# A change to a kernel

A Trainium2 kernel in raw Bass. Each change is traced through the code before it is run; then its result is given, and at the end why.

## The inputs

From the reference program:

~~~python
kernel_name = 'mk_audio_tower_d1_tok_audfeat1024_r4_1b0c00'
~~~

The reference program's inputs, by name, type and shape:

~~~text
x: float32 [16, 375, 256]
L0_tok_W: float32 [256, 768]
L0_tok_b: float32 [256]
L0_attn_Wi: float32 [768, 256]
L0_attn_conv_w: float32 [384, 1, 4]
L0_attn_conv_b: float32 [384]
L0_attn_Wg: float32 [768, 384]
L0_attn_bg: float32 [768]
L0_attn_forget_base: float32 [384]
L0_attn_Wo: float32 [256, 384]
L0_ffn_w1: float32 [1024, 256]
L0_ffn_b1: float32 [1024]
L0_ffn_w2: float32 [256, 1024]
L0_ffn_b2: float32 [256]
~~~

## The kernel

This version passes the check below. Parts that the changes do not touch are left out, as marked.

~~~python
from contextlib import ExitStack
import concourse.bass as bass
from concourse import mybir
ALU = mybir.AluOpType
ACT = mybir.ActivationFunctionType
F32 = mybir.dt.float32
F32R = mybir.dt.float32r
P = 128
NSEQ = 16
T_IN = 375
DIM = 256
SHIFTS = (0, 3, 6)
T = T_IN - SHIFTS[-1]
TP = T + 1
TT = 123
NT = T // TT
KX = DIM // P
HID = 384
KH = HID // P
FF = 1024
KF = FF // P
# ... lines 22 to 24 left out
NJ = len(SHIFTS) * KX
LN_EPS = 1e-5
BETA_EPS = 1e-6
GATE_C = -8.0
S_CONVW, S_CONVB, S_BG, S_BASE, S_B1 = 0, 12, 15, 21, 24
# ... lines 30 to 41 stand in the diff
BANK_E_LAST = (6, 4, 1, 2, 3, 5, 6, 4)
BANK_FFN_LAST = {-2: (2, 3, 5), -1: (7, 0, 1)}
BANK_U = (7, 0, 1)
BANK_GATE = (2, 3, 4)
GATE_ORDER = (2, 0, 1)
BANK_ATT = (5, 6, 4)
BANK_FFN = 2
def need(eng, sem, value):
    if isinstance(value, int) and value <= 0:
        return
# ... lines 52 to 57 stand in the diff
    return isinstance(i, int) and i == k
def tower(nc, xT, wtokT, wiT, wgT, woT, w1T, w2T, params, rows, out):
    with ExitStack() as ctx:
        def sb(name, shape, dt=F32):
            return ctx.enter_context(nc.sbuf_tensor(name, shape, dt))
        def sem(name):
            return ctx.enter_context(nc.semaphore(name))
        ps = ctx.enter_context(nc.psum_tensor("ps", [P, 8, 512], F32))
        tok_wh, tok_wl = sb("tok_wh", [P, NJ, DIM], F32R), sb("tok_wl", [P, NJ, DIM], F32R)
        wi_h, wi_l = sb("wi_h", [P, KX, 2 * HID], F32R), sb("wi_l", [P, KX, 2 * HID], F32R)
        wg_h, wg_l = sb("wg_h", [P, KH, 2 * HID], F32R), sb("wg_l", [P, KH, 2 * HID], F32R)
        wo_h, wo_l = sb("wo_h", [P, KH, DIM], F32R), sb("wo_l", [P, KH, DIM], F32R)
        w1_sign = sb("w1_sign", [P, KX, FF], F32R)
        w2_sign = sb("w2_sign", [P, KF, DIM], F32R)
        stage_a, stage_b = sb("stage_a", [P, 2048]), sb("stage_b", [P, 2048])
        par = sb("par", [P, S_COLS])
        row = sb("row", [P, 2, DIM])
        alpha1 = sb("alpha1", [P, KF])
        alpha2 = sb("alpha2", [P, DIM])
# ... lines 77 to 80 left out
        ones = sb("ones", [P, P])
# ... lines 82 to 98 left out
        u_h, u_l = sb("u_h", [P, KH, TP], F32R), sb("u_l", [P, KH, TP], F32R)
        x1_h, x1_l = (u[:, :, :].rearrange("p a b -> p (a b)")[:, 0:KX * T_IN].rearrange("p (a b) -> p a b", a=KX)
                      for u in (u_h, u_l))
        gate = sb("gate", [P, 2, KH, T])
        decay = sb("decay", [P, KH, T])
        beta = sb("beta", [P, KH, T])
        state = sb("state", [P, KH, T])
        y_h, y_l = sb("y_h", [P, KH, T], F32R), sb("y_l", [P, KH, T], F32R)
        g = sb("g", [P, KF, T])
        stage_c = g[:, :, :].rearrange("p a b -> p (a b)")[:, 0:KH * 2 * HID]
        g_h, g_l = sb("g_h", [P, KF, T], F32R), sb("g_l", [P, KF, T], F32R)
        in_x = [sem("in_x0"), sem("in_x1")]
        in_tok = [sem("in_tok0"), sem("in_tok1")]
        in_wi, in_wg, in_wo = sem("in_wi"), sem("in_wg"), sem("in_wo")
        in_w1, in_w2, in_par, in_row = sem("in_w1"), sem("in_w2"), sem("in_par"), sem("in_row")
        out_stored = [sem("out_stored0"), sem("out_stored1")]
        consts_ready, ident_zero, ident_ready, pads_ready = (
# ... lines 116 to 122 stand in the diff
        tok_done, h_ready = sem("tok_done"), sem("h_ready")
        bn_ready = [sem("bn_ready1"), sem("bn_ready2")]
        sums_ready, terms_ready = [sem("sums1"), sem("sums2")], [sem("terms1"), sem("terms2")]
        veps_ready, rstd_ready = [sem("veps1"), sem("veps2")], [sem("rstd1"), sem("rstd2")]
        xn1_ready, t1_done, xa_hi, xa_lo = sem("xn1_ready"), sem("t1_done"), sem("xa_hi"), sem("xa_lo")
        gi_done = sem("gi_done")
        tap0_ready, taps, u_hi, u_lo = sem("tap0_ready"), sem("taps"), sem("u_hi"), sem("u_lo")
        gate_ready = sem("gate_ready")
        fg_done, tanh_ready = sem("fg_done"), sem("tanh_ready")
        decay_ready, sq_ready, ln_ready, beta_ready = (
            sem("decay_ready"), sem("sq_ready"), sem("ln_ready"), sem("beta_ready"))
        v_ready, xt_ready, scanned, y_ready, y_hi, y_lo = (
            sem("v_ready"), sem("xt_ready"), sem("scanned"), sem("y_ready"), sem("y_hi"), sem("y_lo"))
        att_done, h2_ready = sem("att_done"), sem("h2_ready")
        xn2_ready, t2_done, xb_hi, xb_lo = sem("xn2_ready"), sem("t2_done"), sem("xb_hi"), sem("xb_lo")
        ff1_done, g_ready, g_hi, g_lo = sem("ff1_done"), sem("g_ready"), sem("g_hi"), sem("g_lo")
        ffn_done, ffn_scaled, outb_ready, out_ready = (
            sem("ffn_done"), sem("ffn_scaled"), sem("outb_ready"), sem("out_ready"))
        def raw(a):
            return a.bitcast(F32)
# ... lines 143 to 158 left out
        def _(sp_eng):
            def load(n, p):
                need(sp_eng, x_split, n - 1)
                sp_eng.dma_start(x_raw[:, p], xT[n]).then_inc(in_x[p], 16)
            def store(n, p):
                need(sp_eng, out_ready, n + 1)
                sp_eng.dma_start(out[n], outb[0:TT, p]).then_inc(out_stored[p], 16)
            def store_tiles(n, p):
                for t in range(NT):
                    sp_eng.wait_ge(out_ready, n + 1 + t)
                    sp_eng.dma_start(out[n][:, t], outb[0:TT, p, t]).then_inc(out_stored[p], 16)
            load(0, 0)
            for k in (0, 1):
                cols = slice(k * NJ // 2 * DIM, (k + 1) * NJ // 2 * DIM)
                sp_eng.dma_start(stage_a[:, cols], wtokT[:, cols]).then_inc(in_tok[k], 16)
            sp_eng.dma_start(stage_b[:, 0:KX * 2 * HID], wiT).then_inc(in_wi, 16)
            load(1, 1)
            sp_eng.dma_start(stage_c[:, :], wgT).then_inc(in_wg, 16)
            sp_eng.wait_ge(w_hi, 2)
            sp_eng.wait_ge(w_lo, 2)
# ... lines 179 to 187 stand in the diff
                if exists(i - 1):
                    store(i - 1, 1 - p)
            steps(sp_eng, body)
            store_tiles(NSEQ - 1, (NSEQ - 1) % 2)
            sp_eng.wait_ge(out_stored[0], 16 * (NSEQ // 2))
            sp_eng.wait_ge(out_stored[1], 16 * (NSEQ // 2 - 1 + NT))
        @block.gpsimd
        def _(pool):
            pool.memset(ident[:, :], 0.0).then_inc(ident_zero, 1)
            pool.memset(ones[:, :], 1.0).then_inc(consts_ready, 1)
            pool.memset(mhalf[:, :], -0.5).then_inc(consts_ready, 1)
            pool.memset(ln_bias[:, :], 0.25 * (1.0 + BETA_EPS)).then_inc(consts_ready, 1)
            for padded in (xa_h, xa_l, xb_h, xb_l):
                pool.memset(raw(padded[:, :, T:TP]), 0.0).then_inc(pads_ready, 1)
# ... lines 202 to 204 left out
            pool.wait_ge(consts_ready, 3)
            def split_x(n, p):
                pool.wait_ge(x_hi, n + 1)
                hi, lo = (x1_h, x1_l) if at(n, 1) else (x_h[:, :, :], x_l[:, :, :])
                pool.tensor_tensor(lo, x_raw[:, p], raw(hi), ALU.subtract).then_inc(x_split, 1)
# ... lines 210 to 213 left out
            def residual(n, p):
                rsqrt(n, 1)
                if not at(n, 0) and not at(n, 1):
                    pool.wait_ge(out_stored[p], 8 * (n - p))
# ... lines 218 to 246 stand in the diff
            def finish(n, p):
                pool.wait_ge(outb_ready, n + 1)
                pool.wait_ge(ffn_scaled, n + 1)
                pool.tensor_tensor(outb[0:TT, p], outb[0:TT, p], ffn_s[0:TT], ALU.add).then_inc(out_ready, 1)
            def wg_low(k):
                pool.wait_ge(w_hi, 4)
                pool.tensor_tensor(wg_l[:, k], stage_c[:, k * 2 * HID:(k + 1) * 2 * HID], raw(wg_h[:, k]),
                                   ALU.subtract).then_inc(wg_lo, 1)
# ... lines 255 to 259 left out
            wg_low(2)
            pool.wait_ge(tok_done, 6)
# ... lines 262 to 267 stand in the diff
        def _(act):
            act.dma_start(par[:, :], params).then_inc(in_par, 16)
            act.dma_start(row[:, :, :], rows.partition_broadcast(P)).then_inc(in_row, 16)
            act.wait_ge(sp_step, 2)
            act.activation(sp[:, 2], sp[:, 1], ACT.Exp, scale=-1.0).then_inc(sp_exp, 1)
# ... lines 273 to 281 stand in the diff
                    need(act, tok_done, 3 * n)
                dst = x1_h if at(n, 1) else x_h[:, :, :]
                act.activation(dst, x_raw[:, p], ACT.Copy).then_inc(x_hi, 1)
# ... lines 285 to 289 left out
            hi_part(wi_h[:, :, :].rearrange("p a b -> p (a b)"), stage_b[:, 0:KX * 2 * HID], in_wi)
            hi_part(wg_h[:, :, :].rearrange("p a b -> p (a b)"), stage_c[:, :], in_wg)
            def xa_parts(n, banks):
                for c in range(KX):
                    act.wait_ge(t1_done, 2 * n + c + 1)
                    if c == 0:
                        need(act, gi_done, 6 * n)
                    act.activation(xa_h[:, c, 0:T], ps[:, banks[c], 0:T], ACT.Copy).then_inc(xa_hi, 1)
            def last_tap(n, chunks=range(KH)):
                for c in chunks:
                    act.wait_ge(gi_done, 6 * n + c + 1)
                    if c == 0:
                        need(act, v_ready, n)
                        need(act, u_lo, 3 * n)
# ... lines 304 to 317 stand in the diff
                for m in ms:
                    act.wait_ge(fg_done, 6 * n + m + 1)
                    if m == 0:
                        need(act, scanned, 3 * n)
# ... lines 322 to 328 stand in the diff
                    act.wait_ge(t2_done, 2 * n + c + 1)
                    if c == 0:
                        need(act, ff1_done, 8 * n)
                    act.activation(xb_h[:, c, 0:T], ps[:, banks[c], 0:T], ACT.Copy).then_inc(xb_hi, 1)
            def decays(n):
                act.preload_act_table_set("natural_log_exp_and_others")
                for c in range(KH):
                    if at(n, 0):
                        last_tap(1, [c])
                    act.wait_ge(tanh_ready, 6 * n + c + 1)
# ... lines 339 to 351 stand in the diff
                act.wait_ge(ln_ready, n + 1)
                act.activation(beta[:, :, :], beta[:, :, :], ACT.Exp, scale=0.5).then_inc(beta_ready, 1)
            def ffn_gelu(n, half, chunks=None):
                for c in chunks or range(*parts(n)[half]):
                    act.wait_ge(ff1_done, 8 * n + c + 1)
                    if c == parts(n)[half][0]:
                        need(act, g_lo, 2 * n if at(n, NSEQ - 1) else 2 * n - 1 + half)
                    act.activation(g[:, c], ps[:, e_banks(n)[c], 0:T], ACT.Gelu, scale=alpha1[:, c:c + 1],
                                   bias=par[:, S_B1 + c:S_B1 + c + 1]).then_inc(g_ready, 1)
            def ffn_hi(n, half):
                a, b = parts(n)[half]
                act.wait_ge(g_ready, 8 * n + b)
                need(act, ffn_done, n)
                act.activation(g_h[:, a:b], g[:, a:b],
# ... lines 366 to 371 left out
            def y_part(n):
                act.wait_ge(y_ready, n + 1)
                need(act, att_done, 3 * n)
                act.activation(y_h[:, :, :], state[:, :, :], ACT.Copy).then_inc(y_hi, 1)
# ... lines 376 to 394 stand in the diff
                decays(n)
                act.preload_act_table_set("gelu_and_others")
                gates_tanh(n, range(KH, 2 * KH))
                ffn_gelu(n - 1, 0, range(0, 3))
                y_part_chunk(n, 0)
                ffn_gelu(n - 1, 0, range(3, 4))
                y_part_chunk(n, 1)
                ffn_gelu(n - 1, 0, range(4, 6))
                y_part_chunk(n, 2)
                ffn_hi(n - 1, 0)
                ffn_gelu(n - 1, 1)
                ffn_hi(n - 1, 1)
            def body(i, p):
                if at(i, 0):
                    return first(i, p)
                if at(i, NSEQ - 1):
# ... lines 411 to 417 stand in the diff
                    act.wait_ge(alpha_ready, 1)
                else:
                    xb_parts(i - 1)
                    decays(i)
# ... lines 422 to 433 stand in the diff
            steps(act, body)
            n = NSEQ - 1
            xb_parts(n, BANK_T2_LAST)
            for part in range(len(parts(n))):
                ffn_gelu(n, part)
                ffn_hi(n, part)
        @block.vector
        def _(dve):
            step = [0]
            def sp_op(ins):
                step[0] += 1
                ins.then_inc(sp_step, 1)
# ... lines 446 to 451 left out
            def softplus():
# ... lines 453 to 458 left out
                for k in range(last, 0, -1):
                    src = sp[:, 4] if k < last else sp[:, 5]
                    if k == last:
                        ins = dve.memset(sp[:, 5], 0.0)
                        ins.then_inc(sp_step, 1)
                        step[0] += 1
                        dve.wait_ge(sp_step, step[0])
                    sp_op(dve.scalar_tensor_tensor(out=sp[:, 4], in0=src, scalar=1.0 / (2 * k + 1), in1=sp[:, 3],
                                                   op0=ALU.add, op1=ALU.mult))
                sp_op(dve.scalar_tensor_tensor(out=sp[:, 4], in0=sp[:, 4], scalar=1.0, in1=sp[:, 2],
                                               op0=ALU.add, op1=ALU.mult))
                sp_op(dve.tensor_scalar(sp[:, 0], base, 0.0, 0.5 * GATE_C, ALU.max, ALU.mult))
                sp_op(dve.scalar_tensor_tensor(out=decay_c[:, :], in0=sp[:, 4], scalar=GATE_C, in1=sp[:, 0],
                                               op0=ALU.mult, op1=ALU.add))
                assert step[0] == SP_STEPS
            def lo_part(k, dst, src, hi):
                dve.wait_ge(w_hi, k)
                dve.tensor_tensor(dst, src, raw(hi), ALU.subtract).then_inc(w_lo, 1)
            def flat(a):
                return a[:, :, :].rearrange("p a b -> p (a b)")
            for k in (0, 1):
# ... lines 480 to 491 stand in the diff
                    if t == 0:
                        need(dve, outb_ready, n - 1)
                    dve.tensor_tensor(h[0:TT, p, t], ps[0:TT, BANK_TOK[t], 0:DIM], row[0:TT, 0],
                                      ALU.add).then_inc(h_ready, 1)
                    dve.wait_ge(h_ready, 3 * n + t + 1)
                    dve.bn_stats(stats[0][0:TT, t], h[0:TT, p, t]).then_inc(bn_ready[0], 1)
            def moments(n, which):
                st, mo = stats[which][0:TT], moment[which]
                dve.wait_ge(bn_ready[which], 3 * n + 3)
                dve.tensor_tensor(mo[0:TT, :, 0:2], st[:, :, 1:3], st[:, :, 4:6], ALU.add).then_inc(sums_ready[which], 1)
                dve.tensor_tensor(mo[0:TT, :, 2], st[:, :, 1], st[:, :, 4], ALU.subtract).then_inc(sums_ready[which], 1)
                dve.wait_ge(sums_ready[which], 2 * n + 2)
                dve.tensor_scalar(mo[0:TT, :, 3], mo[0:TT, :, 1], 1.0 / DIM, LN_EPS, ALU.mult,
                                  ALU.add).then_inc(terms_ready[which], 1)
                dve.scalar_tensor_tensor(out=mo[0:TT, :, 4], in0=mo[0:TT, :, 2], scalar=0.25, in1=mo[0:TT, :, 2],
                                         op0=ALU.mult, op1=ALU.mult).then_inc(terms_ready[which], 1)
                dve.tensor_scalar(mean[which][0:TT, :], mo[0:TT, :, 0], 0.5, None, ALU.mult).then_inc(
                    terms_ready[which], 1)
                dve.wait_ge(terms_ready[which], 3 * n + 3)
                dve.tensor_tensor(var_eps[which][0:TT, :], mo[0:TT, :, 3], mo[0:TT, :, 4], ALU.add).then_inc(
                    veps_ready[which], 1)
            def norm(n, p, which, xn, ready, transposed):
                dve.wait_ge(rstd_ready[which], n + 1)
                need(dve, transposed, 2 * n)
                for t in range(NT):
                    dve.tensor_scalar(xn[0:TT, t], h[0:TT, p, t], mean[which][0:TT, t:t + 1],
                                      rstd[which][0:TT, t:t + 1], ALU.subtract, ALU.mult).then_inc(ready, 1)
            def xa_low(n, banks):
                for c in range(KX):
                    dve.wait_ge(xa_hi, 2 * n + c + 1)
                    dve.tensor_tensor(xa_l[:, c, 0:T], ps[:, banks[c], 0:T], raw(xa_h[:, c, 0:T]),
                                      ALU.subtract).then_inc(xa_lo, 1)
# ... lines 524 to 531 left out
            def tap(c, d):
                w = S_CONVW + TAPS * c + 3 - d
                dve.scalar_tensor_tensor(out=uc[:, c, d:T], in0=ps[:, BANK_U[c], 0:T - d],
                                         scalar=par[:, w:w + 1], in1=uc[:, c, d:T],
# ... lines 536 to 549 stand in the diff
                dve.wait_ge(tanh_ready, 6 * n + 6)
                dve.scalar_tensor_tensor(out=state[:, :, :], in0=state[:, :, :], scalar=1.0, in1=uc[:, :, :],
                                         op0=ALU.add, op1=ALU.mult).then_inc(v_ready, 1)
            def xb_low(n, banks=BANK_T2):
                for c in range(KX):
                    dve.wait_ge(xb_hi, 2 * n + c + 1)
                    dve.tensor_tensor(xb_l[:, c, 0:T], ps[:, banks[c], 0:T], raw(xb_h[:, c, 0:T]),
                                      ALU.subtract).then_inc(xb_lo, 1)
            def scale_input(n, a=0, b=KH):
# ... lines 559 to 561 left out
                ins = dve.tensor_tensor(state[:, a:b], state[:, a:b], beta[:, a:b], ALU.mult)
                if b == KH:
                    ins.then_inc(xt_ready, 1)
            def recur(n, chunks=range(KH)):
                dve.wait_ge(xt_ready, n + 1)
                for c in chunks:
                    dve.tensor_tensor_scan(state[:, c], decay[:, c], state[:, c], 0.0, ALU.mult,
                                           ALU.add).then_inc(scanned, 1)
            def gated(n, p):
                dve.wait_ge(scanned, 3 * n + 3)
                dve.wait_ge(gate_ready, 3 * n + 3)
                dve.tensor_tensor(state[:, :, :], state[:, :, :], gate[:, p], ALU.mult).then_inc(y_ready, 1)
            def y_low(n):
                dve.wait_ge(y_hi, n + 1)
                dve.tensor_tensor(y_l[:, :, :], state[:, :, :], raw(y_h[:, :, :]), ALU.subtract).then_inc(y_lo, 1)
            def ffn_low(n, half):
                a, b = parts(n)[half]
                dve.wait_ge(g_hi, 2 * n + half + 1)
                dve.tensor_tensor(g_l[:, a:b], g[:, a:b], raw(g_h[:, a:b]), ALU.subtract).then_inc(g_lo, 1)
            def add_att(n, p):
                banks = BANK_ATT_LAST if at(n, NSEQ - 1) else BANK_ATT
                for t in range(NT):
                    dve.wait_ge(att_done, 3 * n + t + 1)
                    dve.tensor_tensor(h[0:TT, p, t], h[0:TT, p, t], ps[0:TT, banks[t], 0:DIM],
                                      ALU.add).then_inc(h2_ready, 1)
                for t in range(NT):
                    dve.wait_ge(h2_ready, 3 * n + t + 1)
                    dve.bn_stats(stats[1][0:TT, t], h[0:TT, p, t]).then_inc(bn_ready[1], 1)
                moments(n, 1)
            def scale_ffn(n):
                dve.wait_ge(ffn_done, n + 1)
                need(dve, out_ready, n)
                for t in range(NT):
                    ins = dve.tensor_tensor(ffn_s[0:TT, t], ffn_tile(n, t), alpha2[0:TT, :], ALU.mult)
                ins.then_inc(ffn_scaled, 1)
# ... lines 597 to 599 left out
            norm(0, 0, 0, xn1, xn1_ready, t1_done)
            add_tok(1, 1)
# ... lines 602 to 622 stand in the diff
                    dve.wait_ge(decay_ready, 3 * n + c + 1)
                    ins = dve.tensor_tensor(beta[:, c], decay[:, c], decay[:, c], ALU.mult)
                ins.then_inc(sq_ready, 1)
                xb_low(n - 1)
                def input_chunk(c):
                    dve.wait_ge(tanh_ready, 6 * n + KH + c + 1)
                    dve.scalar_tensor_tensor(out=state[:, c], in0=state[:, c], scalar=1.0, in1=uc[:, c],
                                             op0=ALU.add, op1=ALU.mult).then_inc(v_ready, 1)
                def scale_chunk(c):
# ... lines 632 to 634 left out
                    dve.tensor_tensor(state[:, c], state[:, c], beta[:, c], ALU.mult).then_inc(xt_ready, 1)
                def scan_chunk(c):
                    dve.wait_ge(xt_ready, n + 1 + c)
                    dve.tensor_tensor_scan(state[:, c], decay[:, c], state[:, c], 0.0, ALU.mult,
                                           ALU.add).then_inc(scanned, 1)
                def gated_chunk(c):
                    dve.wait_ge(scanned, 3 * n + 1 + c)
                    if c == 0:
                        dve.wait_ge(gate_ready, 3 * n + 3)
                    dve.tensor_tensor(state[:, c], state[:, c], gate[:, p, c], ALU.mult).then_inc(y_ready, 1)
                def low_chunk(c):
                    dve.wait_ge(y_hi, n + 1 + c)
                    dve.tensor_tensor(y_l[:, c], state[:, c], raw(y_h[:, c]), ALU.subtract).then_inc(y_lo, 1)
# ... lines 648 to 667 left out
            def body(i, p):
# ... lines 669 to 673 left out
                if at(i, 1):
                    add_att(0, 0)
                    norm(0, 0, 1, xn2, xn2_ready, t2_done)
# ... lines 677 to 685 stand in the diff
                moments(i + 1, 0)
                scale_input(i, 0, 2)
                norm(i + 1, 1 - p, 0, xn1, xn1_ready, t1_done)
                scale_input(i, 2, 3)
                recur(i, range(0, 1))
# ... lines 691 to 705 stand in the diff
                scale_ffn(i - 1)
            steps(dve, body)
# ... lines 708 to 714 left out
            for t in range(NT):
                dve.wait_ge(ffn_done, n + 1 + t)
                dve.tensor_tensor(ffn_s[0:TT, t], ffn_tile(n, t), alpha2[0:TT, :],
                                  ALU.mult).then_inc(ffn_scaled, 1)
                dve.wait_ge(ffn_scaled, n + 1 + t)
                dve.tensor_tensor(outb[0:TT, p, t], outb[0:TT, p, t], ffn_s[0:TT, t], ALU.add).then_inc(out_ready, 1)
        @block.tensor
        def _(pe):
            def split_product(acc, pairs, first=True, last=True):
                for k, (a, b) in enumerate(pairs):
                    ins = pe.matmul(acc, a, b, start=(first and k == 0), stop=(last and k == len(pairs) - 1))
                return ins
            def A(n):
                pe.wait_ge(x_split, n + 1)
                xs = (x1_h, x1_l) if at(n, 1) else (x_h, x_l)
                for t in range(NT):
# ... lines 731 to 737 stand in the diff
                        f0 = t * TT + SHIFTS[j // KX]
                        xh, xl = (x[:, j % KX, f0:f0 + TT] for x in xs)
                        ins = split_product(ps[0:TT, BANK_TOK[t], 0:DIM],
                                            [(xh, tok_wh[:, j]), (xh, tok_wl[:, j]), (xl, tok_wh[:, j])],
                                            j == 0, j == NJ - 1)
                    ins.then_inc(tok_done, 1)
            def transposes(n, xn, ready, banks, done):
                for t in range(NT):
                    pe.wait_ge(ready, 3 * n + t + 1)
                    for c in range(KX):
                        ins = pe.transpose(ps[:, banks[c], t * TT:(t + 1) * TT], xn[0:TT, t, c * P:(c + 1) * P],
                                           ident[0:TT, 0:TT])
                        if t == NT - 1:
                            ins.then_inc(done, 1)
            def B(n, prev):
                for m in range(2 * KH):
                    held = {2: 5, 3: 3, 4: 4, 5: 2}
                    if exists(prev) and m in held:
                        pe.wait_ge(g_ready, 8 * prev + held[m] + 1)
# ... lines 757 to 763 stand in the diff
                        wh, wl = wi_h[:, k, f0:f0 + P], wi_l[:, k, f0:f0 + P]
                        if m == 0:
                            pe.wait_ge(xa_lo, 2 * n + k + 1)
# ... lines 767 to 793 stand in the diff
                        pe.wait_ge(g_ready, 8 * prev + 7 + t)
                    else:
                        pe.wait_ge(gate_ready, 3 * (n + 1) + 1)
                    for k in range(KH):
# ... lines 798 to 800 left out
                        ins = split_product(ps[0:TT, banks[t], 0:DIM],
                                            [(yh, wo_h[:, k]), (yh, wo_l[:, k]), (yl, wo_h[:, k])],
                                            k == 0, k == KH - 1)
# ... lines 804 to 811 stand in the diff
                            pe.wait_ge(tanh_ready, 6 * (n + 1) + held[c])
                    elif c < 3 and exists(n + 1):
                        pe.wait_ge(tanh_ready, 6 * (n + 1) + 4 + c)
# ... lines 815 to 820 left out
                    for k in range(KX):
                        if c == 0:
                            pe.wait_ge(xb_lo, 2 * n + k + 1)
                        w = w1_sign[:, k, c * P:(c + 1) * P]
                        ins = split_product(ps[:, e_banks(n)[c], 0:TP], [(w, xb_h[:, k]), (w, xb_l[:, k])],
                                            k == 0, k == KX - 1)
                    ins.then_inc(ff1_done, 1)
            def ffn_pairs(t, a, b):
                return [(gp[:, c, t * TT:(t + 1) * TT], w2_sign[:, c]) for c in range(a, b) for gp in (g_h, g_l)]
# ... lines 830 to 837 stand in the diff
                            pe.wait_ge(g_lo, 2 * n + k + 1)
                        ins = split_product(ffn_tile(n, t), ffn_pairs(t, a, b), a == 0, b == KF)
                ins.then_inc(ffn_done, 1)
            def F_last(n):
                for k, (a, b) in enumerate(parts(n)):
                    pe.wait_ge(g_lo, 2 * n + k + 1)
                    for t in range(NT):
                        if at(n, NSEQ - 2) and k == 0 and t == 2:
                            pe.wait_ge(g_ready, 8 * n + 6)
                        ins = split_product(ffn_tile(n, t), ffn_pairs(t, a, b), a == 0, b == KF)
                        if b == KF and (t == NT - 1 or at(n, NSEQ - 1)):
                            ins.then_inc(ffn_done, 1)
# ... lines 850 to 855 left out
            B(0, -1)
            pe.wait_ge(wg_lo, KH)
# ... lines 858 to 892 stand in the diff
                    A(i + 1)
                E(i - 1, 0)
# ... lines 895 to 905 stand in the diff
            n = NSEQ - 1
            transposes(n, xn2, xn2_ready, BANK_T2_LAST, t2_done)
# ... lines 908 to 913 left out
def kernel(x, L0_tok_W, L0_tok_b, L0_attn_Wi, L0_attn_conv_w, L0_attn_conv_b, L0_attn_Wg, L0_attn_bg,
# ... lines 915 to 918 left out
    def cols(v):
        return np.asarray(v).reshape(-1, P).T
# ... lines 921 to 939 left out
~~~

## The check

Each version is built for the chip and then run in the instruction-level simulator with its race detector on. The run must end, and the outputs must be finite and agree with the reference within bounds. A version can fail by a data race, a semaphore race, a deadlock, NaN or inf, wrong values, a read of memory that it has not written, or a refusal by the build. The simulator fills memory that was never written with NaN and refuses most reads of bytes that still belong to an earlier tile. The race detector takes semaphore waits and drains, with what follows from them, as order. Queue order serves between TensorE's matmuls and transposes, except in the row-tile case below; on another engine it does not order a compute instruction's write after an earlier compute instruction's read, whatever the distance. It also counts as data races, when nothing orders them, two engines on one PSUM bank and 32-partition quadrant, reads included; two matmuls from different row tiles of one tiling mode into one bank and quadrant; and two Pool instructions in which different Q7 cores both read or both write the same 16 partitions, the cores being counted from each operand's start partition. A wait on an engine's compute instruction covers its earlier compute instructions. Most reads of SBUF or PSUM bytes last written under another tensor's name are refused, padding included.

## Change 1, to the kernel above

~~~diff
--- before.py
+++ after.py
@@ -30,12 +30,14 @@
 S_COLS = 32
 SP_STEPS = 20
 BANK_FG = (7, 0, 1, 5, 6, 4)
+BANK_FG_FIRST = (5, 6, 7, 0, 1, 4)
 BANK_T2 = (2, 3)
 BANK_TOK = (7, 0, 1)
 BANK_E = (5, 6, 4, 2, 3, 1, 5, 6)
 BANK_T1 = (7, 0)
 BANK_T1_FIRST = (5, 6)
 BANK_T1_SECOND = (2, 3)
+BANK_ALPHA = (2, 3)
 BANK_E_NEXT_LAST = (7, 0, 1, 2, 3, 5, 6, 4)
 BANK_ATT_LAST = (7, 0, 1)
 BANK_T2_LAST = (7, 0)
@@ -52,6 +54,8 @@
     eng.wait_ge(sem, value)
 def parts(n):
     return LAST_PART if at(n, NSEQ - 1) else PART
+def fg_banks(n):
+    return BANK_FG_FIRST if at(n, 0) or at(n, 1) else BANK_FG
 def e_banks(n):
     return BANK_E_NEXT_LAST if at(n, NSEQ - 2) else BANK_E_LAST if at(n, NSEQ - 1) else BANK_E
 def at(i, k):
@@ -116,7 +120,7 @@
             sem("consts_ready"), sem("ident_zero"), sem("ident_ready"), sem("pads_ready"))
         w_hi, w_lo, wg_lo = sem("w_hi"), sem("w_lo"), sem("wg_lo")
         sp_step, sp_exp = sem("sp_step"), sem("sp_exp")
-        sign_part, signs_ready = sem("sign_part"), sem("signs_ready")
+        sign_part, signs_ready, w2_step = sem("sign_part"), sem("signs_ready"), sem("w2_step")
         folded = sem("folded")
         abs_ready, alpha_sum, alpha_ready = sem("abs_ready"), sem("alpha_sum"), sem("alpha_ready")
         x_hi, x_split = sem("x_hi"), sem("x_split")
@@ -179,9 +183,9 @@
             sp_eng.dma_start(stage_a[:, :], w1T).then_inc(in_w1, 16)
             sp_eng.wait_ge(w_hi, 4)
             sp_eng.wait_ge(w_lo, 3)
+            sp_eng.dma_start(stage_b[:, :], w2T).then_inc(in_w2, 16)
             sp_eng.wait_ge(wg_lo, KH)
             sp_eng.dma_start(stage_c[:, 0:KH * DIM], woT).then_inc(in_wo, 16)
-            sp_eng.dma_start(stage_b[:, :], w2T).then_inc(in_w2, 16)
             def body(i, p):
                 if exists(i + 2):
                     load(i + 2, p)
@@ -218,29 +222,36 @@
                 for t in range(NT):
                     ins = pool.tensor_tensor(outb[0:TT, p, t], h[0:TT, p, t], row[0:TT, 1], ALU.add)
                 ins.then_inc(outb_ready, 1)
-            folds = []
-            def fold(k, stage, columns):
-                pool.wait_ge(abs_ready, k + 1)
-                half = KX * FF // 2
-                while half >= columns:
-                    pool.tensor_tensor(stage[:, 0:half], stage[:, 0:half], stage[:, half:2 * half],
+            def w2_signs():
+                flat_sign = w2_sign[:, :, :].rearrange("p a b -> p (a b)")
+                positive = g_h[:, :, :].rearrange("p a b -> p (a b)")[:, 0:KF * DIM]
+                pool.wait_ge(in_w2, 16)
+                pool.tensor_scalar(flat_sign, stage_b[:, :], 0.0, None, ALU.is_lt).then_inc(w2_step, 1)
+                pool.tensor_scalar(positive, stage_b[:, :], 0.0, None, ALU.is_gt).then_inc(w2_step, 1)
+                pool.wait_ge(w2_step, 2)
+                pool.tensor_tensor(flat_sign, raw(positive), raw(flat_sign), ALU.subtract).then_inc(w2_step, 1)
+                pool.wait_ge(w2_step, 3)
+                pool.tensor_tensor(stage_b[:, :], stage_b[:, :], raw(flat_sign), ALU.mult).then_inc(w2_step, 1)
+                pool.wait_ge(w2_step, 4)
+            def fold_w2():
+                half = KF * DIM // 2
+                for k in range(3):
+                    pool.tensor_tensor(stage_b[:, 0:half], stage_b[:, 0:half], stage_b[:, half:2 * half],
                                        ALU.add).then_inc(folded, 1)
-                    folds.append(half)
-                    if half > columns:
-                        pool.wait_ge(folded, len(folds))
+                    pool.wait_ge(folded, k + 1)
                     half //= 2
+            def fold_w1():
+                pool.wait_ge(abs_ready, 1)
+                pool.tensor_tensor(stage_a[:, 0:FF], stage_a[:, 0:FF], stage_a[:, FF:2 * FF],
+                                   ALU.add).then_inc(folded, 1)
             def body(i, p):
                 if at(i, 1):
                     residual(0, 0)
                 if exists(i + 1) and not at(i, 0):
                     rsqrt(i + 1, 0)
-                if at(i, 1):
-                    fold(1, stage_b, DIM)
                 if exists(i + 2):
                     split_x(i + 2, p)
-                if at(i, 0):
-                    fold(0, stage_a, FF)
-                else:
+                if not at(i, 0):
                     residual(i, p)
                 if exists(i - 1):
                     finish(i - 1, 1 - p)
@@ -262,6 +273,9 @@
             for padded in (u_h, u_l):
                 pool.memset(raw(padded[:, :, T:TP]), 0.0).then_inc(pads_ready, 1)
             rsqrt(1, 0)
+            w2_signs()
+            fold_w2()
+            fold_w1()
             pool.wait_ge(in_row, 16)
             steps(pool, body)
         @block.scalar
@@ -273,9 +287,9 @@
             def hi_part(dst, src, arrived):
                 act.wait_ge(arrived, 16)
                 act.activation(dst, src, ACT.Copy).then_inc(w_hi, 1)
-            def magnitudes(k, stage):
-                act.wait_ge(signs_ready, k + 1)
-                act.activation(stage[:, :], stage[:, :], ACT.Abs).then_inc(abs_ready, 1)
+            def w1_magnitudes():
+                act.wait_ge(signs_ready, 1)
+                act.activation(stage_a[:, :], stage_a[:, :], ACT.Abs).then_inc(abs_ready, 1)
             def x_part(n, p):
                 act.wait_ge(in_x[p], 8 * (n - p) + 16)
                 if not at(n, 1):
@@ -304,14 +318,14 @@
                     act.activation(uc[:, c], ps[:, BANK_U[c], 0:T], ACT.Identity,
                                    scale=par[:, S_CONVW + TAPS * c + 3:S_CONVW + TAPS * c + 4],
                                    bias=par[:, S_CONVB + c:S_CONVB + c + 1]).then_inc(tap0_ready, 1)
-            def gate_gelu(n, p):
+            def gate_gelu(n, p, chunks=GATE_ORDER):
                 act.wait_ge(gi_done, 6 * n + 2 * KH)
                 need(act, y_ready, n - 1)
-                for c in GATE_ORDER:
+                for c in chunks:
                     act.activation(gate[:, p, c], ps[:, BANK_GATE[c], 0:T], ACT.Gelu).then_inc(gate_ready, 1)
-            def u_parts(n):
+            def u_parts(n, chunks=range(KH)):
                 need(act, fg_done, 6 * n)
-                for c in range(KH):
+                for c in chunks:
                     act.wait_ge(taps, 9 * n + 3 * (c + 1) if at(n, 0) or at(n, 1) else 9 * n + 6 + c + 1)
                     act.activation(u_h[:, c, 0:T], uc[:, c], ACT.Copy).then_inc(u_hi, 1)
             def gates_tanh(n, ms=range(2 * KH)):
@@ -322,7 +336,7 @@
                     if m == KH:
                         need(act, y_lo, n)
                     dst = decay[:, m] if m < KH else state[:, m - KH]
-                    act.activation(dst, ps[:, BANK_FG[m], 0:T], ACT.Tanh, scale=0.5,
+                    act.activation(dst, ps[:, fg_banks(n)[m], 0:T], ACT.Tanh, scale=0.5,
                                    bias=half_bg[:, m:m + 1]).then_inc(tanh_ready, 1)
             def xb_parts(n, banks=BANK_T2):
                 for c in range(KX):
@@ -339,13 +353,15 @@
                     act.activation(decay[:, c], decay[:, c], ACT.Exp, scale=decay_c[:, c:c + 1],
                                    bias=decay_c[:, c:c + 1]).then_inc(decay_ready, 1)
                 if at(n, 0):
-                    u_parts(1)
+                    u_parts(1, range(0, 2))
                 if at(n, NSEQ - 1):
                     xb_parts(n - 1)
                 else:
                     act.wait_ge(decay_ready, 3 * n + 3)
                     need(act, xt_ready, n)
                     act.activation(beta[:, :, :], decay[:, :, :], ACT.Square).then_inc(sq_ready, 1)
+                if at(n, 0):
+                    u_parts(1, range(2, 3))
                 act.wait_ge(sq_ready, n + 1)
                 act.activation(beta[:, :, :], beta[:, :, :], ACT.Ln, scale=-0.25,
                                bias=ln_bias[:, 0:1]).then_inc(ln_ready, 1)
@@ -376,19 +392,19 @@
             act.wait_ge(in_par, 16)
             xa_parts(0, BANK_T1_FIRST)
             last_tap(0)
+            u_parts(0)
             gate_gelu(0, 0)
-            u_parts(0)
             hi_part(wo_h[:, :, :].rearrange("p a b -> p (a b)"), stage_c[:, 0:KH * DIM], in_wo)
             def first(i, p):
                 gates_tanh(0, range(KH))
                 xa_parts(1, BANK_T1_SECOND)
+                w1_magnitudes()
                 gates_tanh(0, range(KH, 2 * KH))
                 act.wait_ge(sp_step, SP_STEPS)
                 decays(0)
                 gate_gelu(1, 1)
                 y_part(0)
                 x_part(2, 0)
-                magnitudes(0, stage_a)
             def last(i, p):
                 n = NSEQ - 1
                 gates_tanh(n, range(KH))
@@ -411,7 +427,6 @@
                     return last(i, p)
                 gates_tanh(i)
                 if at(i, 1):
-                    magnitudes(1, stage_b)
                     decays(i)
                     xb_parts(i - 1)
                     act.wait_ge(w_lo, 4)
@@ -422,12 +437,13 @@
                 ffn_gelu(i - 1, 0, range(0, 3))
                 xa_parts(i + 1, BANK_T1)
                 ffn_gelu(i - 1, 0, range(3, 6))
+                ffn_gelu(i - 1, 1)
+                y_part(i)
                 ffn_hi(i - 1, 0)
-                y_part(i)
-                ffn_gelu(i - 1, 1)
+                gate_gelu(i + 1, 1 - p, GATE_ORDER[:1])
                 last_tap(i + 1)
                 ffn_hi(i - 1, 1)
-                gate_gelu(i + 1, 1 - p)
+                gate_gelu(i + 1, 1 - p, GATE_ORDER[1:])
                 if exists(i + 2):
                     x_part(i + 2, p)
                 u_parts(i + 1)
@@ -480,12 +496,12 @@
                 js = slice(k * NJ // 2, (k + 1) * NJ // 2)
                 lo_part(k + 1, tok_wl[:, js], tok_raw[:, js], tok_wh[:, js])
             lo_part(3, flat(wi_l), stage_b[:, 0:KX * 2 * HID], flat(wi_h))
-            def signs(k, dst, stage, arrived):
-                dve.wait_ge(arrived, 16)
-                dve.tensor_scalar(dst, stage, 0.0, None, ALU.is_lt).then_inc(sign_part, 1)
-                dve.wait_ge(sign_part, k)
-                dve.scalar_tensor_tensor(out=dst, in0=stage, scalar=0.0, in1=raw(dst), op0=ALU.is_gt,
-                                         op1=ALU.subtract).then_inc(signs_ready, 1)
+            def w1_signs():
+                dve.wait_ge(in_w1, 16)
+                dve.tensor_scalar(flat(w1_sign), stage_a[:, :], 0.0, None, ALU.is_lt).then_inc(sign_part, 1)
+                dve.wait_ge(sign_part, 1)
+                dve.scalar_tensor_tensor(out=flat(w1_sign), in0=stage_a[:, :], scalar=0.0, in1=raw(flat(w1_sign)),
+                                         op0=ALU.is_gt, op1=ALU.subtract).then_inc(signs_ready, 1)
             def add_tok(n, p):
                 for t in range(NT):
                     dve.wait_ge(tok_done, 3 * n + t + 1)
@@ -536,14 +552,17 @@
                                          op0=ALU.mult, op1=ALU.add).then_inc(taps, 1)
             def conv_by_chunk(n):
                 for c in range(KH):
+                    if c == 2:
+                        u_low(n, [0])
                     for d in range(1, TAPS):
                         if d == 1:
                             dve.wait_ge(tap0_ready, 3 * n + c + 1)
                         else:
                             dve.wait_ge(taps, 9 * n + 3 * c + d - 1)
                         tap(c, d)
-            def u_low(n):
-                for c in range(KH):
+                u_low(n, [1, 2])
+            def u_low(n, chunks=range(KH)):
+                for c in chunks:
                     dve.wait_ge(u_hi, 3 * n + c + 1)
                     dve.tensor_tensor(u_l[:, c, 0:T], uc[:, c], raw(u_h[:, c, 0:T]), ALU.subtract).then_inc(u_lo, 1)
             def input_term(n):
@@ -602,21 +621,24 @@
             xa_low(0, BANK_T1_FIRST)
             moments(1, 0)
             conv_by_chunk(0)
-            u_low(0)
             norm(1, 1, 0, xn1, xn1_ready, t1_done)
+            w1_signs()
+            xa_low(1, BANK_T1_SECOND)
             softplus()
             lo_part(5, flat(wo_l), stage_c[:, 0:KH * DIM], flat(wo_h))
             def first(i, p):
-                xa_low(1, BANK_T1_SECOND)
-                signs(1, flat(w1_sign), stage_a[:, :], in_w1)
                 input_term(0)
                 conv_by_chunk(1)
-                u_low(1)
                 scale_input(0)
                 recur(0)
                 gated(0, 0)
                 y_low(0)
-                signs(2, flat(w2_sign), stage_b[:, :], in_w2)
+                dve.wait_ge(alpha_sum, 1)
+                dve.tensor_scalar(alpha1[:, :], ps[:, BANK_ALPHA[0], 0:2 * KF:2], 1.0 / DIM, None,
+                                  ALU.mult).then_inc(alpha_ready, 1)
+                dve.wait_ge(alpha_sum, 2)
+                dve.tensor_scalar(alpha2[:, :], ps[:, BANK_ALPHA[1], 0:DIM], 1.0 / FF, None,
+                                  ALU.mult).then_inc(alpha_ready, 1)
             def last(i, p):
                 n = NSEQ - 1
                 for c in range(KH):
@@ -677,9 +699,6 @@
                     dve.wait_ge(xn2_ready, NT)
                     add_tok(2, 0)
                     xb_low(0)
-                    dve.wait_ge(alpha_sum, 1)
-                    dve.tensor_scalar(alpha1[:, :], ps[:, BANK_ATT[2], 0:2 * KF:2], 1.0 / DIM, None,
-                                      ALU.mult).then_inc(alpha_ready, 1)
                 else:
                     xb_low(i - 1)
                     add_tok(i + 1, 1 - p)
@@ -691,15 +710,11 @@
                 xa_low(i + 1, BANK_T1)
                 recur(i, range(1, KH))
                 gated(i, p)
+                y_low(i)
                 ffn_low(i - 1, 0)
-                y_low(i)
                 conv(i + 1, (1,))
                 ffn_low(i - 1, 1)
                 conv(i + 1, (2, 3))
-                if at(i, 1):
-                    dve.wait_ge(alpha_sum, 2)
-                    dve.tensor_scalar(alpha2[:, :], ps[:, BANK_FFN + 1, 0:DIM], 1.0 / FF, None,
-                                      ALU.mult).then_inc(alpha_ready, 1)
                 u_low(i + 1)
                 add_att(i, p)
                 norm(i, p, 1, xn2, xn2_ready, t2_done)
@@ -731,7 +746,7 @@
                     if at(n, 1):
                         pe.wait_ge(h_ready, t + 1)
                     else:
-                        need(pe, tanh_ready, 6 * (n - 1) + t + 1)
+                        need(pe, tanh_ready, 6 * (n - 1) + t + (3 if at(n, 2) else 1))
                     for j in range(NJ):
                         if at(n, 0) and t == 0 and j % (NJ // 2) == 0:
                             pe.wait_ge(w_lo, 1 + 2 * j // NJ)
@@ -757,7 +772,7 @@
                     if at(n, 0) and m < KH:
                         pe.wait_ge(h_ready, NT + m + 1)
                     if at(n, 1) and m in (0, 1, 2, 5):
-                        pe.wait_ge(tanh_ready, m + 1)
+                        pe.wait_ge(tanh_ready, 6 if m == 5 else m + 3)
                     bank = BANK_U[m] if m < KH else BANK_GATE[m - KH]
                     f0 = HID + m * P if m < KH else (m - KH) * P
                     for k in range(KX):
@@ -767,27 +782,41 @@
                         ins = split_product(ps[:, bank, 0:TP], [(wh, xa_h[:, k]), (wl, xa_h[:, k]), (wh, xa_l[:, k])],
                                             k == 0, k == KX - 1)
                     ins.then_inc(gi_done, 1)
-            def C(n, ms=range(2 * KH)):
-                for m in ms:
-                    if at(n, 1):
-                        if m == 2 * KH - 1:
-                            pe.wait_ge(gate_ready, 4)
-                    elif m >= KH and not at(n, 0):
-                        need(pe, h2_ready, 3 * (n - 1) + (m - KH) + 1)
-                    if at(n, 0) and m == KH:
-                        pe.wait_ge(xa_lo, 2)
+            def gate_part(n, m, k):
+                wh, wl = wg_h[:, k, m * P:(m + 1) * P], wg_l[:, k, m * P:(m + 1) * P]
+                return split_product(ps[:, fg_banks(n)[m], 0:TP], [(wh, u_h[:, k]), (wl, u_h[:, k]), (wh, u_l[:, k])],
+                                     k == 0, k == KH - 1)
+            def C_forget(n):
+                if at(n, 0) or at(n, 1):
                     for k in range(KH):
-                        wh, wl = wg_h[:, k, m * P:(m + 1) * P], wg_l[:, k, m * P:(m + 1) * P]
+                        pe.wait_ge(u_lo, 3 * n + k + 1)
+                        for m in range(KH):
+                            if k == KH - 1:
+                                gate_part(n, m, k).then_inc(fg_done, 1)
+                            else:
+                                gate_part(n, m, k)
+                    return
+                for m in range(KH):
+                    for k in range(KH):
                         if m == 0:
                             pe.wait_ge(u_lo, 3 * n + k + 1)
-                        ins = split_product(ps[:, BANK_FG[m], 0:TP], [(wh, u_h[:, k]), (wl, u_h[:, k]), (wh, u_l[:, k])],
-                                            k == 0, k == KH - 1)
+                        ins = gate_part(n, m, k)
+                    ins.then_inc(fg_done, 1)
+            def C_input(n):
+                for m in range(KH, 2 * KH):
+                    if at(n, 0) or at(n, 1):
+                        if m == 2 * KH - 1:
+                            pe.wait_ge(gate_ready, 3 * n + 1)
+                    else:
+                        pe.wait_ge(h2_ready, 3 * (n - 1) + (m - KH) + 1)
+                    for k in range(KH):
+                        ins = gate_part(n, m, k)
                     ins.then_inc(fg_done, 1)
             def D(n, prev):
                 banks = BANK_ATT_LAST if at(n, NSEQ - 1) else BANK_ATT
                 for t in range(NT):
                     if at(n, 0):
-                        pe.wait_ge(tanh_ready, 6 + KH + t + 1)
+                        pe.wait_ge(tanh_ready, 6 + (1, 2, 6)[t])
                     elif at(n, NSEQ - 1):
                         pe.wait_ge(g_ready, 8 * prev + t + 1)
                     elif t < 2:
@@ -804,8 +833,6 @@
                     ins.then_inc(att_done, 1)
             def E(n, half):
                 for c in range(*parts(n)[half]):
-                    if at(n, 0) and c == 2:
-                        pe.wait_ge(alpha_ready, 1)
                     if at(n, NSEQ - 2):
                         held = {0: 1, 1: 2, 2: 3, 5: 4, 6: 5, 7: 6}
                         if c in held:
@@ -830,8 +857,6 @@
             def F(n):
                 if exists(n + 2):
                     pe.wait_ge(gate_ready, 3 * (n + 2) + 3)
-                if at(n, 0):
-                    pe.wait_ge(alpha_ready, 2)
                 for t in range(NT):
                     for k, (a, b) in enumerate(parts(n)):
                         if t == 0:
@@ -858,35 +883,39 @@
             pe.wait_ge(pads_ready, 6)
             def body(i, p):
                 if at(i, 0):
-                    C(0, range(KH))
+                    C_forget(0)
                     pe.wait_ge(gate_ready, 3)
                     transposes(1, xn1, xn1_ready, BANK_T1_SECOND, t1_done)
-                    C(0, range(KH, 2 * KH))
+                    C_input(0)
                     B(1, -1)
                     return
                 if at(i, NSEQ - 1):
-                    C(i, range(KH))
+                    C_forget(i)
                     pe.wait_ge(ffn_scaled, i - 1)
                     transposes(i - 1, xn2, xn2_ready, BANK_T2, t2_done)
-                    C(i, range(KH, 2 * KH))
+                    C_input(i)
                     E(i - 1, 0)
                     E(i - 1, 1)
                     D(i, i - 1)
                     F_last(i - 1)
                     return
-                C(i)
+                C_forget(i)
+                C_input(i)
                 if at(i, 1):
+                    pe.wait_ge(consts_ready, 3)
+                    pe.wait_ge(folded, 4)
+                    pe.wait_ge(gate_ready, 6)
+                    for c in range(KF):
+                        ins = pe.matmul(ps[:, BANK_ALPHA[0], 2 * c:2 * c + 2], stage_a[:, c * P:(c + 1) * P],
+                                        ones[:, 0:2], start=True, stop=True)
+                    ins.then_inc(alpha_sum, 1)
+                    pe.matmul(ps[:, BANK_ALPHA[1], 0:DIM], ones[:, :], stage_b[:, 0:DIM], start=True,
+                              stop=True).then_inc(alpha_sum, 1)
                     pe.wait_ge(w_lo, 4)
                     D(0, -1)
                     A(2)
+                    pe.wait_ge(alpha_ready, 2)
                     transposes(0, xn2, xn2_ready, BANK_T2, t2_done)
-                    pe.wait_ge(consts_ready, 3)
-                    pe.wait_ge(folded, 1)
-                    pe.wait_ge(h2_ready, 3)
-                    for c in range(KF):
-                        ins = pe.matmul(ps[:, BANK_ATT[2], 2 * c:2 * c + 2], stage_a[:, c * P:(c + 1) * P],
-                                        ones[:, 0:2], start=True, stop=True)
-                    ins.then_inc(alpha_sum, 1)
                 else:
                     pe.wait_ge(ffn_scaled, i - 1)
                     transposes(i - 1, xn2, xn2_ready, BANK_T2, t2_done)
@@ -895,11 +924,6 @@
                 transposes(i + 1, xn1, xn1_ready, BANK_T1, t1_done)
                 E(i - 1, 1)
                 B(i + 1, i - 1)
-                if at(i, 1):
-                    pe.wait_ge(folded, 4)
-                    pe.wait_ge(gate_ready, 3 * (i + 1) + 3)
-                    pe.matmul(ps[:, BANK_FFN + 1, 0:DIM], ones[:, :], stage_b[:, 0:DIM], start=True,
-                              stop=True).then_inc(alpha_sum, 1)
                 D(i, i - 1)
                 F(i - 1)
             steps(pe, body)
~~~

### Trace

1. Hunks in order.
 - New bank tuples `BANK_FG_FIRST = (5, 6, 7, 0, 1, 4)` and `BANK_ALPHA = (2, 3)`, and `fg_banks(n)`.
 - Semaphore `w2_step`.
 - The w2T DMA into `stage_b` is issued before the wo DMA.
 - Pool: `w2_signs`, `fold_w2`, `fold_w1` before the loop; `fold` leaves the bodies. Touches `w2_sign`, `g_h`, `stage_b`, `stage_a`, `folded`.
 - ACT: `w1_magnitudes` only; `gate_gelu` and `u_parts` take chunks; `u_parts(1)` is split around Square; `u_parts(0)` precedes `gate_gelu(0, 0)`; the general body is reordered.
 - DVE: `w1_signs` and `xa_low(1)` move before `softplus`; `u_low` is split inside `conv_by_chunk`; both alphas move to the end of `first`; `y_low` precedes `ffn_low(i-1, 0)`.
 - PE: new wait values in A, B and D; C is split; alpha matmuls use banks 2 and 3; two `alpha_ready` waits in E and F become one before `transposes(0, ...)`.

2. Early w2T load. `stage_b` held wi. Its readers are ACT's third `hi_part` (`w_hi` 3) and DVE's `lo_part(3, ...)` (`w_lo` 3). The DMA stands after waits `w_hi` 4 and `w_lo` 3, so both reads are over. The wo DMA still waits `wg_lo` KH.

3. `w2_signs`. Instructions 1 and 2 read `stage_b` and write `w2_sign` and 2048 columns of `g_h` (it has 8*369 = 2952). Instruction 3 waits 2, instruction 4 waits 3, `fold_w2` starts after 4. The Trainium skill's GPSIMD page warns that consecutive Pool instructions are no barrier between Q7 cores; here each dependence has a semaphore wait. All operands are SBUF over partitions 0-127. The sign is (w>0)-(w<0), and w times it is |w|. Both matmul-side outputs are F32R, written as such. The folds run half = 1024, 512, 256, leaving DIM columns, with `folded` 3.

4. Does Pool's use of `g_h` meet ACT's `ffn_hi(0, 0)`? PE waits `folded` 4 before the alpha matmuls, and later `transposes(0, ...)` raises `t2_done`, which ACT's `xb_parts(0)` waits on before any `ffn_hi`. Ordered. The same `folded` wait covers PE's read of `w2_sign` in F(0).

5. `fold_w1` now blocks Pool before its loop. It needs `abs_ready` 1, thus `signs_ready` 1, thus DVE `w1_signs` after `norm(1, ...)`. That norm needs `rstd_ready` from `rsqrt(1, 0)`, which Pool issues before `w2_signs`. ACT reaches `w1_magnitudes` after `gates_tanh(0, range(KH))` (C_forget(0)) and `xa_parts(1)` (`t1_done` 3, 4). Neither needs Pool's later work. ACT's earlier `hi_part(wo)` needs `wg_lo` 3, raised before too. No cycle. `stage_a` in place: DVE's two reads precede `signs_ready`. The single fold adds columns 1024-2047 into 0-1023; `folded` becomes 4.

6. `conv_by_chunk(0)`. DVE taps chunks 0 and 1 (`taps` 6), then `u_low(0, [0])` waits `u_hi` 1. ACT has issued all of `last_tap(0)` before `u_parts(0)`, whose first wait is `taps` 3. Satisfied. Chunk 2 follows (`taps` 9), then `u_hi` 2, 3. Early `u_parts(0)` writes `u_h`, once x1: `taps` 3 follows `gi_done` 1, and B(0) waits `h_ready` 4, whose add needs A(1)'s t=0 product. Does it cover A(1)'s t=1, 2? The PE prologue lines are left out, but B(0) m=1, 2 write banks 0, 1 after `h_ready` 5, 6, and `last_tap(0)` completes all three `gi_done` waits before `u_parts(0)`. `h_ready` 6 needs A(1) complete. Closed.

7. C_forget(0) banks. At k=0 it waits `u_lo` 1 and writes 5, 6, 7. Banks 5, 6 were T1 for sequence 0; B(0) waited `xa_lo` 1, 2. Bank 7 is U[0]; DVE's taps of chunk 0 precede `u_low([0])`, and ACT's tap precedes `u_hi` 1. Chunk 2's taps meanwhile read bank 1, and ACT's gelu reads 4, 2, 3. Disjoint. Three groups are open at once, but in three banks; the skill's PSUM page confines `first_mm` clearing to one bank. `fg_done` 1, 2, 3 fall at k=2 in order m=0, 1, 2, matching ACT's waits.

8. C_input(0): banks 0, 1, 4. All taps precede `u_lo` 2, and PE has waited 3; bank 4 is the first gelu, and `gate_ready` 3 was waited. The removed `xa_lo` 2 wait stood before writes to banks 5, 6, no longer made here, and only repeated B(0)'s. `transposes(1)` on 2, 3 stands after `gate_ready` 3.

9. B(1). m=0 bank 7 was FG m=2: wait 3. m=1 bank 0 was m=3: wait 4. m=2 bank 1 was m=4: wait 5. m=5 bank 4: wait 6. m=3, 4 use T1_SECOND banks, released by `xa_lo` 3, 4 at m=0. Exact.

10. `decays(0)`. ACT taps chunks of sequence 1, then `u_parts(1, range(0, 2))` waits `taps` 12 and 15. DVE reaches both before `u_low(1, [0])` waits `u_hi` 4. Then `taps` 18 is raised, and after Square ACT's chunk 2 follows; DVE takes `u_hi` 5, 6. `u_h` overwriting waits `fg_done` 6. No cycle; `beta_ready` comes later and only `scale_input(0)` follows.

11. C(1). Banks 5, 6, 7 after `u_lo` 4; tanh(0) was fully waited in B(1). Bank 0 and 1 readers end by `u_lo` 6; bank 4 waits `gate_ready` 4, the first gelu of sequence 1 (chunk 2, bank 4). Correct.

12. Alphas. PE waits `gate_ready` 6, so ACT is off banks 2, 3. `alpha_sum` 1 releases bank 2, 2 releases bank 3; DVE reads each after. Could DVE at the end of `first` starve PE? PE needs `u_lo` 6, `folded` 4, `gate_ready` 6, all earlier on their engines. Then `transposes(0, ...)` on 2, 3 waits `alpha_ready` 2. ACT still waits `alpha_ready` 1 before its gelu, and DVE's use of `alpha2` follows `ffn_done`, behind PE's wait. E and F lose nothing, since both follow that wait.

13. D(0) and A(2). D banks 5, 6, 4 were FG(1) m=0, 1, 5: waits 7, 8, 12. A(2) banks 7, 0, 1 were m=2, 3, 4: waits 9, 10, 11 from 6+t+3. Exact. E(0) on 5, 6, 4 follows `xn2_ready`, hence DVE's attention reads; bank 1 follows `add_tok(2)` by `xb_lo`. From n=2 `fg_banks` gives `BANK_FG`, and A(3) waits 12+t+1 as its banks require.

14. General ACT order, i=5. `ffn_gelu(4, 1)` needs `ff1_done` 39, 40; PE's E(4,1) follows transposes(6), whose `norm(6)` needs no `y_hi`. Lines 815-820 of E are left out. Writing g[6:8] waits `g_lo` 8. `y_part(5)` needs `y_ready` 6, from `gated(5)` with `gate_ready` 18 of the previous trip. DVE then `y_low`, `ffn_low`, matching ACT's `y_part`, `ffn_hi`. `gate_gelu(6, ..., (2,))` needs all of B(6), which needs `xa_lo` and `g_ready`, not `last_tap`. Its increment is still first, so D(5)'s t=2 wait `gate_ready` 19 names bank 4; F(4) waits 21. No cycle.

15. Last trip: C_forget(15), `ffn_scaled`, transposes, C_input(15) keep the old order and waits. `gate_gelu(15)` finishes in body 14 in two pieces, total 48, as F(13) expects.

16. Weighing: no fault followed from any step. The riskiest new access is C_forget's k-outer write into bank 7 while later conv chunks run, closed by `u_low(n, [0])` standing after the taps of chunks 0 and 1. Residual risk lies in left-out waits of E and in the Pool compare instructions. The forecast is that the run ends with correct values.

Verdict before the run: it passes the check (chance of passing: 85 in 100).

### Result

The version passed the check.

## Why change 1 passed

A near version failed with a data race:

~~~text
PsumBankConflict: PSUM bank conflict (core 0): PE WRITE(ps) and the earlier DVE READ(ps) both use PSUM bank 1, partitions 0-31, and nothing orders them: the earlier instruction is DVE instruction #43 and engine PE is only synchronized with DVE instructions through #42.
[cut]
~~~

From that version to this one (the hunks that bear on the fault; 5 others are left out):

~~~diff
--- before.py
+++ after.py
@@ -31,4 +31,5 @@
 SP_STEPS = 20
 BANK_FG = (7, 0, 1, 5, 6, 4)
+BANK_FG_FIRST = (5, 6, 7, 0, 1, 4)
 BANK_T2 = (2, 3)
 BANK_TOK = (7, 0, 1)
@@ -54,4 +55,6 @@
 def parts(n):
     return LAST_PART if at(n, NSEQ - 1) else PART
+def fg_banks(n):
+    return BANK_FG_FIRST if at(n, 0) or at(n, 1) else BANK_FG
 def e_banks(n):
     return BANK_E_NEXT_LAST if at(n, NSEQ - 2) else BANK_E_LAST if at(n, NSEQ - 1) else BANK_E
@@ -782,5 +785,5 @@
             def gate_part(n, m, k):
                 wh, wl = wg_h[:, k, m * P:(m + 1) * P], wg_l[:, k, m * P:(m + 1) * P]
-                return split_product(ps[:, BANK_FG[m], 0:TP], [(wh, u_h[:, k]), (wl, u_h[:, k]), (wh, u_l[:, k])],
+                return split_product(ps[:, fg_banks(n)[m], 0:TP], [(wh, u_h[:, k]), (wl, u_h[:, k]), (wh, u_l[:, k])],
                                      k == 0, k == KH - 1)
             def C_forget(n):
~~~

`C_forget(0)` now loops `k` outside `m`. After `pe.wait_ge(u_lo, 3 * n + k + 1)` with value 1, it opens all three forget banks. `u_low(n, [0])` stands before chunk 2's taps, so `u_lo` 1 covers only chunks 0 and 1. Those taps read banks 7 and 0. Chunk 2's taps then read `BANK_U[2]`, bank 1.

`BANK_FG_FIRST = (5, 6, 7, 0, 1, 4)`, used through `fg_banks(n)` in `gate_part`, keeps bank 1 out of the forget phase. It is written at m = 4 in `C_input`, after PE has waited for `u_lo` 3, which follows every tap.

The near version wrote `ps[:, BANK_FG[m], 0:TP]`. Its m = 2 went to bank 1 at k = 0. The message names a PE write and DVE read #43 on bank 1, with PE synchronized through #42. Likely #42 is the first `u_low` and #43 is chunk 2's first tap.

The deciding rule is in the check and in the Trainium skill's PSUM page: two engines on one bank and quadrant need an order. The skill reports `PSUM_COLLISION` and wrong data on trn2. The near version on a chip: not run.

Against the kernel before change 1, the waits in `B(1)`, `A(2)` and `D(0)` are renumbered for the moved banks. `C_input` has no renumbered wait for them: it drops the `xa_lo` 2 wait that had stood before the writes to banks 5 and 6 and only repeated the one in `B(0)`, and its m = 5 stays on bank 4 behind `gate_ready`.

The trace in hindsight. The forecast was right. Step 7 decided it: forget banks 5, 6 and 7 against chunk 2's taps on bank 1. Step 16 names bank 7 and the place of `u_low(n, [0])`. That line protects bank 7, while the near version's fault was on bank 1, kept clear by the bank tuple that step 7 had checked. Recounted waits agree: 3, 4, 5, 6 in `B(1)`; 9, 10, 11 in `A(2)`; 7, 8, 12 in `D(0)`; `gate_ready` 19, 21 and 48. Step 6 touches a left-out PE prologue, and step 14 rests on left-out lines of `E` and on the unprinted `PART`. The pass settles the doubts about `E` and the Pool compare instructions for the check only.

To carry over. When an accumulation loop is turned so that several PSUM banks open on the first partial operand, list each bank's earlier readers and test them against that first wait, not the last. When the banks are permuted, recount every later wait that names the old position.
